# A change to a kernel

A Trainium2 kernel in Tile for eight cores. Each change is traced through the code before it is run; then its result is given, and at the end why.

## The inputs

From the reference program:

~~~python
kernel_name = 'mk_conv_preact_d2_conv_nchw768_32eb48'
~~~

The reference program's inputs, by name, type and shape, before any split over the cores:

~~~text
x: bfloat16 [2, 768, 64, 64]
L0_conv_in_proj_w: bfloat16 [1536, 768]
L0_conv_conv_w: bfloat16 [1536, 1, 3, 3]
L0_conv_conv_b: bfloat16 [1536]
L0_conv_x_proj_w: bfloat16 [56, 1536]
L0_conv_dt_w: bfloat16 [1, 1536, 48]
L0_conv_dt_b: bfloat16 [1, 1536]
L0_conv_A_log: bfloat16 [1, 1536, 4]
L0_conv_D_param: bfloat16 [1, 1536]
L0_conv_ln_g: bfloat16 [1536]
L0_conv_ln_b: bfloat16 [1536]
L0_conv_out_proj_w: bfloat16 [768, 1536]
L1_conv_W_qkv: bfloat16 [768, 768]
L1_conv_W_out: bfloat16 [768, 768]
L1_conv_temp: bfloat16 [12, 1]
~~~

## The kernel

This version passes the check below.

~~~python
import concourse.bass as bass
import concourse.tile as tile
from concourse import mybir
from contextlib import ExitStack
from concourse.libnrt import PhysicalAddress, logical_to_physical_core_id, get_dma_mask_from_physical
from concourse.kernels.custom_comms.operand import DstId, remote_transfer
BF = mybir.dt.bfloat16
F32 = mybir.dt.float32
AF = mybir.ActivationFunctionType
ALU = mybir.AluOpType
AX = mybir.AxisListType
ET = mybir.EngineType
G8 = [list(range(8))]
H = 512
ARMS = 512
NU = 8
TK = 64
GROUPS = [(0, 1), (2, 3), (4, 5), (6,), (7,)]
LAG = 1
LA = 5
def input_shard_spec():
    q = ("core_b", "hbm")
    return {
        "L0_conv_in_proj_w": (q, None),
        "L0_conv_conv_w": (q, None, None, None),
        "L0_conv_conv_b": (q,),
        "L0_conv_x_proj_w": (None, q),
        "L0_conv_dt_w": (None, q, None),
        "L0_conv_dt_b": (None, q),
        "L0_conv_A_log": (None, q, None),
        "L0_conv_D_param": (None, q),
    }
def kernel(tc: tile.TileContext, ins: dict, outs: list) -> None:
    with tc.manual_schedule(engines={ET.PE, ET.Activation, ET.DVE, ET.Pool, ET.SP}):
        body(tc, ins, outs)
def body(tc, ins, outs):
    nc = tc.nc
    PE, V, S, P, SY = nc.tensor, nc.vector, nc.scalar, nc.gpsimd, nc.sync
    x = ins["x"].rearrange("b c h w -> b c (h w)")
    out = outs[0].rearrange("b c h w -> b c (h w)")
    def gather(dst, src, repeat, kind="repeat"):
        with tc.collective(replica_groups=G8, shared_outs=[dst], sems=1) as cc:
            (recv,) = cc.sems
            inc = cc.remote_dma_broadcast_einops(dst, src, remote_sem=recv, **{kind: repeat})
            cc.wait_inc(recv, inc, acquire=[dst])
    es = ExitStack()
    cst = es.enter_context(tc.tile_pool(name="cst", bufs=1))
    wrk = es.enter_context(tc.tile_pool(name="wrk", bufs=2))
    drm = es.enter_context(tc.tile_pool(name="drm", bufs=2, space=bass.MemoryType.DRAM))
    pp = es.enter_context(tc.psum_pool(name="pp", bufs=2))
    def psum(tag, shape=(128, H), dtype=F32):
        return pp.tile(list(shape), dtype, name=tag, tag=tag, bufs={"cv": 3, "ms": 1}.get(tag, 2))
    pid_sy = SY.snap(SY.partition_id())
    bsy = SY.snap(pid_sy // 4)
    inw = wrk.tile([128, 3, 768], BF, name="inw", tag="dgx", bufs=1)
    xtt = wrk.tile([128, 2, 6, H], BF, name="xtt", tag="rep")
    xt = [xtt[:, 0], xtt[:, 1]]
    xk = x.rearrange("b (k p) l -> b p k l", p=128)
    for h in range(2):
        for b in range(2):
            SY.dma_start(out=xt[b][:, 3 * h:3 * h + 3], in_=xk[b, :, 3 * h:3 * h + 3, bass.ds(pid_sy * H, H)])
    def small(shape, src, name, dtype=BF):
        t = cst.tile(shape, dtype, name=name)
        S.dma_start(out=t[:], in_=src)
        return t
    with nc.allow_non_contiguous_dma("small parameter loads"):
        cw_b = small([128, 3, 9], ins["L0_conv_conv_w"].rearrange("(j p) o a b -> p j (o a b)", p=128), "cw_b")
        cb_b = small([128, 3], ins["L0_conv_conv_b"].rearrange("(j p) -> p j", p=128), "cb_b")
        xpw = small([56, 384], ins["L0_conv_x_proj_w"][:, :], "xpw")
        dtw = small([128, 3, 48], ins["L0_conv_dt_w"].rearrange("o (j p) r -> p (o j) r", p=128), "dtw")
        dtb_b = small([128, 3], ins["L0_conv_dt_b"].rearrange("o (j p) -> p (o j)", p=128), "dtb_b")
        al_b = small([128, 3, 4], ins["L0_conv_A_log"].rearrange("o (j p) n -> p (o j) n", p=128), "al_b")
        dp_b = small([128, 3], ins["L0_conv_D_param"].rearrange("o (j p) -> p (o j)", p=128), "dp_b")
        tp_b = small([128, 12], ins["L1_conv_temp"].rearrange("h o -> (h o)").partition_broadcast(128), "tp_b")
    SY.dma_start(out=inw[:], in_=ins["L0_conv_in_proj_w"].rearrange("(j p) c -> p j c", p=128))
    xc = {}
    def load_x(c):
        xc[c] = wrk.tile([128, 6, H], BF, name="xc")
        SY.dma_start(out=xc[c][:], in_=xk[bass.ds(bsy, 1), :, :, c * H:(c + 1) * H].rearrange("b p k l -> p (b k) l"))
    stg = {}
    nt = {}
    def ow_nat(m):
        if m % 2 == 0:
            nt[m // 2] = wrk.tile([128, 2, 1536], BF, name="nat", tag=("Bc", "Bc", "yr")[m // 2])
        stg[m] = nt[m // 2][:, m % 2]
        SY.dma_start(out=stg[m], in_=ins["L0_conv_out_proj_w"][m * 128:(m + 1) * 128, :])
    load_x(0)
    pid_v = V.partition_id()
    bv = V.snap(pid_v // 4)
    pid_t = PE.partition_id()
    bt4 = PE.snap((pid_t // 4) * 4)
    ident = cst.tile([128, 128], BF, name="ident")
    identf = cst.tile([128, 128], F32, name="identf")
    for t in (ident, identf):
        P.memset(t[:], 1.0)
        P.affine_select(out=t[:], in_=t[:], compare_op=ALU.is_equal, fill=0.0, base=0,
                        pattern=[[-1, 128]], channel_multiplier=1)
    def band(shape, pattern, cm, width, val, name, dtype=F32, pool=None):
        t = pool[0].tile(shape, dtype, name=name, **pool[1]) if pool else cst.tile(shape, dtype, name=name)
        P.memset(t[:], val)
        P.affine_select(out=t[:], in_=t[:], compare_op=ALU.is_ge, fill=0.0, base=0,
                        pattern=pattern, channel_multiplier=cm)
        P.affine_select(out=t[:], in_=t[:], compare_op=ALU.is_ge, fill=0.0, base=width - 1,
                        pattern=[[-a, n] for a, n in pattern], channel_multiplier=-cm)
        return t
    eg = band([128, 6, 32], [[128, 6], [-24, 32]], 1, 24, 1.0 / 192.0, "eg")
    egt = band([32, 768], [[1, 768]], -24, 24, 1.0, "egt", BF)
    id64 = cst.tile([128, 64], F32, name="id64")
    P.tensor_tensor(id64[:], identf[:, 0:64], identf[:, 64:128], ALU.add)
    nhalf = cst.tile([128, 4], F32, name="nhalf")
    P.memset(nhalf[:], -0.5)
    def group_affine(mva, n, name):
        st = cst.tile([128, 6, n, 2], F32, name=name + "_s")
        V.tensor_reduce(st[:].rearrange("p k b s -> p (k b s)"), mva[:].rearrange("p r f -> p f r"), AX.X, ALU.add)
        g_ps = psum("ms", [32, n, 2])
        for k in range(6):
            PE.matmul(g_ps[:], eg[:, k, :], st[:, k], start=(k == 0), stop=(k == 5))
        g = cst.tile([32, n, 2], F32, name=name + "_g")
        V.tensor_copy(g[:], g_ps[:])
        v = cst.tile([32, n], F32, name=name + "_v")
        V.tensor_tensor(v[:], g[:, :, 0], g[:, :, 0], ALU.mult)
        V.tensor_tensor(v[:], g[:, :, 1], v[:], ALU.subtract)
        V.tensor_scalar(v[:], v[:], 0.0, 1e-5, ALU.max, ALU.add)
        r = cst.tile([32, n, 2], F32, name=name + "_r")
        P.tensor_tensor(r[:, :, 0], v[:], nhalf[0:32, 0:n], ALU.pow)
        V.scalar_tensor_tensor(r[:, :, 1], g[:, :, 0], -1.0, r[:, :, 0], ALU.mult, ALU.mult)
        r3 = cst.tile([32, 3, 2 * n], BF, name=name + "_r3")
        rf = r[:].rearrange("p b s -> p (b s)")
        V.tensor_copy(r3[:, 0], rf)
        V.tensor_tensor(rf, rf, r3[:, 0], ALU.subtract)
        V.tensor_copy(r3[:, 1], rf)
        V.tensor_tensor(r3[:, 2], rf, r3[:, 1], ALU.subtract)
        o_ps = psum("ms", [128, 6, 2 * n])
        for k in range(6):
            for i in range(3):
                PE.matmul(o_ps[:, k], egt[:, k * 128:(k + 1) * 128], r3[:, i], start=(i == 0), stop=(i == 2))
        o = cst.tile([128, 6, n, 2], F32, name=name + "_o")
        V.tensor_copy(o[:], o_ps[:].rearrange("p k (b s) -> p k b s", s=2))
        return o
    def square_mean(mv, n):
        tmp = wrk.tile([128, 12], F32, name="mtmp")
        V.tensor_tensor(tmp[:, 0:n], mv[:, :, 0], mv[:, :, 0], ALU.mult)
        V.tensor_tensor(mv[:, :, 1], mv[:, :, 1], tmp[:, 0:n], ALU.add)
    mv = cst.tile([128, 12, 2], F32, name="mv")
    nd = 8
    scr = wrk.tile([128, H], BF, name="scr", tag="db", bufs=6)
    for i in range(nd, 12):
        k, b = divmod(i, 2)
        S.activation(scr[:], xt[b][:, k], AF.Copy, scale=1.0 / H, accum_out=mv[:, i, 0:1])
        S.activation(scr[:], xt[b][:, k], AF.Square, scale=float(H) ** -0.5, accum_out=mv[:, i, 1:2])
    bs = cst.tile([128, 8, 6], F32, name="bs")
    for i in range(nd):
        k, b = divmod(i, 2)
        V.bn_stats(bs[:, i], xt[b][:, k])
        V.bn_aggr(mv[:, i], bs[:, i])
    square_mean(mv[:, 0:nd], nd)
    mva = cst.tile([128, 8, 24], F32, name="mva")
    gather(mva[:], mv[:].rearrange("p k s -> p (k s)"), "R p f -> S p R f")
    gate = drm.tile([1, 8], F32, name="gate")
    SY.dma_start(out=gate[:], in_=mva[0:1, :, 0])
    load_x(1)
    gb = wrk.tile([128, 2, 1536], BF, name="gbc", tag="yr")
    stg["g"], stg["b"] = gb[:, 0], gb[:, 1]
    for m in range(2):
        ow_nat(m)
    SY.dma_start(out=stg["g"], in_=ins["L0_conv_ln_g"][:].partition_broadcast(128))
    SY.dma_start(out=stg["b"], in_=ins["L0_conv_ln_b"][:].partition_broadcast(128))
    inT = wrk.tile([128, 6, 384], BF, name="inT", tag="xp", bufs=3)
    for k in range(6):
        tp = psum("ya", [128, 384], BF)
        for j in range(3):
            PE.transpose(tp[:, j * 128:(j + 1) * 128], inw[:, j, k * 128:(k + 1) * 128], ident[:])
        S.copy(inT[:, k], tp[:])
    def to_f32(t, shape, name):
        o = cst.tile(shape, F32, name=name)
        V.tensor_copy(o[:], t[:])
        return o
    cb = to_f32(cb_b, [128, 3], "cb")
    dtb = to_f32(dtb_b, [128, 3], "dtb")
    dp = to_f32(dp_b, [128, 3], "dp")
    dD = cst.tile([128, 3, 128], BF, name="dD")
    id3 = cst.tile([96, 32], F32, name="id3")
    cwr = cst.tile([96, 3, 4, 3], F32, name="cwr")
    for dx in range(3):
        P.tensor_copy(id3[32 * dx:32 * dx + 32], identf[32 * dx:32 * dx + 32, 32 * dx:32 * dx + 32])
        for c in range(4):
            P.tensor_copy(cwr[32 * dx:32 * dx + 32, :, c, :], cw_b[32 * c:32 * c + 32, :, dx:9:3])
    wc = cst.tile([96, 36, 32], BF, name="wc")
    V.tensor_tensor(wc[:], id3[:].unsqueeze(1).broadcast_to([96, 36, 32]),
                    cwr[:].rearrange("p j c d -> p (j c d)").unsqueeze(2).broadcast_to([96, 36, 32]), ALU.mult)
    xpT = cst.tile([128, 3, 56], BF, name="xpT")
    dtT = cst.tile([48, 384], BF, name="dtT")
    tp = psum("ya", [128, 3, 56], BF)
    for j in range(3):
        PE.transpose(tp[:, j], xpw[:, j * 128:(j + 1) * 128], ident[0:56, 0:56])
    S.copy(xpT[:], tp[:])
    tp = psum("ya", [48, 384], BF)
    for j in range(3):
        PE.transpose(tp[:, j * 128:(j + 1) * 128], dtw[:, j], ident[:])
    S.copy(dtT[:], tp[:])
    owT = cst.tile([128, 12, 768], BF, name="owT", tag="owT")
    wb = cst.tile([128, 6], F32, name="wb")
    def ow_prep(m):
        nat = stg[m]
        pr = wrk.tile([128, 1536], BF, name="owp", tag="yb")
        V.scalar_tensor_tensor(pr[:], nat, 1.0, stg["b"], ALU.mult, ALU.mult, accum_out=wb[:, m:m + 1])
        sm = wrk.tile([128, 1], F32, name="owm")
        V.scalar_tensor_tensor(nat, nat, 1.0, stg["g"], ALU.mult, ALU.mult, accum_out=sm[:])
        V.tensor_scalar(sm[:], sm[:], -1.0 / 1536.0, None, ALU.mult)
        V.tensor_scalar(nat, nat, sm[:], None, ALU.add)
    def ow_tr(m):
        for a, b in ((0, 8), (8, 12)):
            tp = psum("cv", [128, b - a, 128], BF)
            for k in range(a, b):
                PE.transpose(tp[:, k - a], stg[m][:, k * 128:(k + 1) * 128], ident[:])
            S.copy(owT[:, a:b, m * 128:(m + 1) * 128], tp[:])
    ga1 = group_affine(mva, 2, "g1")
    own = cst.tile([128, 6, 1, 2], F32, name="own")
    V.tensor_copy(own[:], ga1[:, :, bass.ds(bv, 1), :])
    inS = cst.tile([128, 6, 384], BF, name="inS")
    for k in range(6):
        V.tensor_scalar(inS[:, k], inT[:, k], own[:, k, 0, 0:1], None, ALU.mult)
    tb = cst.tile([128, 6], BF, name="tb")
    V.tensor_copy(tb[:], own[:, :, 0, 1])
    ib = cst.tile([128, 3], F32, name="ib")
    def in_bias():
        ps = psum("ms", [128, 3])
        for j in range(3):
            for k in range(6):
                PE.matmul(ps[:, j:j + 1], inT[:, k, j * 128:(j + 1) * 128], tb[:, k:k + 1], start=(k == 0), stop=(k == 5))
        V.tensor_copy(ib[:], ps[:])
    A = cst.tile([128, 3, 4], F32, name="A")
    xp, rp, u, xd, dgx, de, Bc, xs = {}, {}, {}, {}, {}, {}, {}, {}
    def in_proj(i, j):
        if j == 0:
            xp[i] = wrk.tile([128, 3, 10, 66], BF, name="xp", bufs=3)
            P.memset(xp[i][:, :, :, 0:66:65], 0.0)
            if i == 0:
                P.memset(xp[i][:, :, 0, :], 0.0)
            if i == 7:
                P.memset(xp[i][:, :, 9, :], 0.0)
        ps = psum("mm")
        for k in range(6):
            PE.matmul(ps[:], inS[:, k, j * 128:(j + 1) * 128], xc[i][:, k], start=(k == 0), stop=(k == 5))
        if 0 < i < 6 and j == 2:
            load_x(i + 2)
        def evac():
            S.activation(xp[i][:, j, 1:9, 1:65], ps[:].rearrange("p (a b) -> p a b", b=64),
                         AF.Identity, bias=ib[:, j:j + 1])
            if j == 2 and i > 0:
                if i > 1:
                    P.tensor_copy(xp[i - 1][:, :, 9, 1:65], xp[i][:, :, 1, 1:65])
                P.tensor_copy(xp[i][:, :, 0, 1:65], xp[i - 1][:, :, 8, 1:65])
                if i > 1:
                    spread(i - 1)
                if i == 7:
                    spread(7)
        return evac
    def in_proj_row():
        ps = psum("ms", [128, 3, 64])
        for j in range(3):
            for k in range(6):
                PE.matmul(ps[:, j], inS[:, k, j * 128:(j + 1) * 128], xc[1][:, k, 0:64], start=(k == 0), stop=(k == 5))
        for j in range(3):
            S.activation(xp[0][:, j, 9, 1:65], ps[:, j], AF.Identity, bias=ib[:, j:j + 1])
    def spread(i):
        rp[i] = wrk.tile([96, 3, 4, 660], BF, name="rep")
        for c in range(4):
            src = xp[i][32 * c:32 * c + 32].rearrange("p j a b -> p j (a b)")
            for dx in range(3):
                SY.dma_start(out=rp[i][32 * dx:32 * dx + 32, :, c, 0:658], in_=src[:, :, dx:dx + 658])
    def conv(i, j):
        ps = psum("cv")
        for dy in range(3):
            for c in range(4):
                PE.matmul(ps[32 * c:32 * c + 32].rearrange("p (a b) -> p a b", b=64), wc[:, (4 * j + c) * 3 + dy],
                          rp[i][:, j, c, dy * 66:dy * 66 + 528].rearrange("p (a b) -> p a b", b=66)[:, :, 0:64],
                          start=(dy == 0), stop=(dy == 2), tile_position=(0, 32 * c))
        def evac():
            if j == 0:
                u[i] = wrk.tile([128, 3, H], BF, name="u", bufs=3)
            S.activation(u[i][:, j], ps[:], AF.Silu, bias=cb[:, j:j + 1])
        return evac
    def xproj(i):
        ps = psum("ms", [56, H])
        for j in range(3):
            PE.matmul(ps[:], xpT[:, j], u[i][:, j], start=(j == 0), stop=(j == 2))
        def evac():
            xd[i] = wrk.tile([56, H], BF, name="xd")
            S.copy(xd[i][:], ps[:])
            def send():
                dgx[i] = wrk.tile([56, 8, H], BF, name="dgx", bufs=1)
                gather(dgx[i][:], xd[i][:], "R p f -> S p R f")
            return send
        return evac
    def xsum(i):
        Bc[i] = wrk.tile([128, 8, H], BF, name="Bc")
        ps = psum("ms", [56, H])
        for r in range(4):
            PE.matmul(ps[:], ident[0:56, 0:56], dgx[i][:, bass.ds(bt4 + r, 1), :].rearrange("p o f -> p (o f)"),
                      start=(r == 0), stop=(r == 3))
        def evac():
            xs[i] = wrk.tile([56, H], BF, name="xs")
            S.copy(xs[i][:], ps[:])
            if i == 0:
                return
            bcd = drm.tile([8, H], BF, name="bcd")
            SY.dma_start(out=bcd[:], in_=xs[i][48:56, :])
            for n in range(0, 8, 4):
                SY.dma_start(out=Bc[i][:, n:n + 4], in_=bcd[n:n + 4, :].rearrange("n t -> (n t)").partition_broadcast(128))
        return evac
    def rows0():
        for n in (0, 4, 1, 5, 2, 6, 3, 7):
            ps = psum("mm")
            PE.matmul(ps[:], ident[0:56, 48 + n:49 + n].broadcast_to([56, 128]), xs[0][:], start=True, stop=True)
            V.tensor_copy(Bc[0][:, n], ps[:])
    def dtproj(i):
        ps = [psum("mm"), psum("mm"), psum("ms")]
        for j in range(3):
            PE.matmul(ps[j][:], dtT[:, j * 128:(j + 1) * 128], xs[i][0:48, :], start=True, stop=True)
        def evac():
            de[i] = wrk.tile([128, 3, H], BF, name="de")
            for j in range(3):
                S.activation(de[i][:, j], ps[j][:], AF.Softplus, bias=dtb[:, j:j + 1])
        return evac
    hs = cst.tile([128, 12], F32, name="hs")
    V.memset(hs[:], 0.0)
    steps = [(k, j, n) for k in range(NU) for j in range(3) for n in range(4)]
    NS = len(steps)
    dA, db, hh, gg, dus, ya, yb, yr = {}, {}, {}, {}, {}, {}, {}, {}
    group_of = {k: g for g, ks in enumerate(GROUPS) for k in ks}
    def ahead(s):
        k, j, n = steps[s]
        if n == 0:
            dus[j] = wrk.tile([128, H], BF, name="du")
            V.tensor_tensor(dus[j][:], de[k][:, j], u[k][:, j], ALU.mult)
        dA[s] = wrk.tile([128, H], F32, name="dA", bufs=6)
        S.activation(dA[s][:], de[k][:, j], AF.Exp, scale=A[:, j, n:n + 1])
        db[s] = wrk.tile([128, H], BF, name="db", bufs=6)
        P.tensor_tensor(db[s][:], dus[j][:], Bc[k][:, n], ALU.mult)
    def scan(s):
        k, j, n = steps[s]
        hh[s] = wrk.tile([128, H], BF, name="hh", bufs=3)
        V.tensor_tensor_scan(hh[s][:], dA[s][:], db[s][:], hs[:, 4 * j + n:4 * j + n + 1], ALU.mult, ALU.add)
    def cmul(s):
        k, j, n = steps[s]
        gg[s] = wrk.tile([128, H], BF, name="g", bufs=5)
        V.tensor_tensor(gg[s][:], hh[s][:], Bc[k][:, 4 + n], ALU.mult)
        P.tensor_copy(hs[:, 4 * j + n:4 * j + n + 1], hh[s][:, H - 1:H])
    def yacc(s):
        k, j, n = steps[s]
        if n == 0:
            if j == 0:
                yb[k] = wrk.tile([128, 8, 3, TK], BF, name="yb")
            ya[j] = psum("ya")
            PE.matmul(ya[j][:], dD[:, j], u[k][:, j], start=True, stop=False)
        PE.matmul(ya[j][:], ident[:], gg[s][:], start=False, stop=(n == 3))
        def evac():
            S.copy(yb[k][:, :, j, :], ya[j][:].rearrange("p (s t) -> p s t", t=TK))
            def send():
                g = group_of[k]
                n0 = GROUPS[g].index(k)
                if n0 == 0:
                    yr[g] = wrk.tile([128, 8, 3, TO[g] + 2], BF, name="yr")
                    P.memset(yr[g][:, :, :, TO[g]:TO[g] + 1], 1.0)
                gather(yr[g][:, :, :, n0 * TK:(n0 + 1) * TK], yb[k][:], "R p S c f -> S p R c f", "rearrange")
            return (3 if k < NU - 1 else 0, send) if j == 2 else None
        return evac if n == 3 else None
    xr = cst.tile([128, 6, 2, 512], BF, name="xr")
    def xr_load(k):
        for b in range(2):
            SY.dma_start(out=xr[:, :, b, k * TK:(k + 1) * TK], in_=xk[b, :, :, bass.ds(pid_sy * TK + k * H, TK)])
    NG = len(GROUPS)
    TO = [TK * len(g) for g in GROUPS]
    OFF = [TK * g[0] for g in GROUPS]
    bs2 = cst.tile([128, 6, 2, NG, 6], F32, name="bs2")
    op = {}
    def split(k):
        n = TO[k]
        return [(slice(64 * b, 64 * b + n), 0, (0, 64 * b)) for b in range(2)] if n == 64 else [(slice(0, n), b, (0, 0)) for b in range(2)]
    def op_stats(k):
        n = TO[k]
        nb = 2 if n == 128 else 1
        ps = psum("ms", [128, nb, n + 1])
        for d in range(12):
            for b, (rw, f, pos) in enumerate(split(k)):
                if nb == 1:
                    y = yr[k][:, 4 * b + d // 3, d % 3, :]
                    PE.matmul(ps[rw, f], y[:, 0:n], y[:, 0:n + 1], start=(d == 0), stop=(d == 11), tile_position=pos)
        if nb == 2:
            for b in range(2):
                for d in range(12):
                    y = yr[k][:, 4 * b + d // 3, d % 3, :]
                    PE.matmul(ps[:, b], y[:, 0:n], y[:, 0:n + 1], start=(d == 0), stop=(d == 11))
        def rest():
            sm = wrk.tile([128, 2, 2], F32, name="sm")
            V.tensor_scalar(sm[:, 0:nb, 0], ps[:, :, n], 1.0 / 1536.0, None, ALU.mult)
            for f in range(nb):
                jk = wrk.tile([128, 128], BF, name="jk", bufs=1)
                V.scalar_tensor_tensor(jk[:, 0:n], ps[:, f, 0:n], 1.0 / 1536.0, (identf if nb == 2 else id64)[:], ALU.mult, ALU.mult,
                                       accum_out=sm[:, f, 1:2])
            vv = wrk.tile([128, 2], F32, name="vv")
            V.tensor_tensor(vv[:, 0:nb], sm[:, 0:nb, 0], sm[:, 0:nb, 0], ALU.mult)
            V.tensor_tensor(vv[:, 0:nb], sm[:, 0:nb, 1], vv[:, 0:nb], ALU.subtract)
            V.tensor_scalar(vv[:, 0:nb], vv[:, 0:nb], 0.0, 1e-5, ALU.max, ALU.add)
            op["rs", k] = wrk.tile([128, 2], F32, name="rs")
            P.tensor_tensor(op["rs", k][:, 0:nb], vv[:, 0:nb], nhalf[:, 0:nb], ALU.pow)
        return rest
    def op_mm(k, h, b=None):
        ps = psum("cv", [128, 384])
        sp = split(k)
        for d in range(12):
            for bb in ((0, 1) if b is None else (b,)):
                rw, f, pos = sp[bb]
                y = yr[k][:, 4 * bb + d // 3, d % 3, 0:TO[k]]
                if b is None:
                    PE.matmul(ps[rw], y, owT[:, d, 384 * h:384 * h + 384], start=(d == 0), stop=(d == 11), tile_position=pos)
                else:
                    PE.matmul(ps[:], y, owT[:, d, 384 * h:384 * h + 384], start=(d == 0), stop=(d == 11))
        def rest():
            z = op["z", h, b or 0] = wrk.tile([128, 384], BF, name="z", bufs=4)
            S.activation(z[:], ps[:], AF.Identity, scale=op["rs", k][:, (b or 0):(b or 0) + 1])
        return rest
    def op_tr(k, m):
        n = TO[k]
        nb = 2 if n == 128 else 1
        x1 = xr[:, m, :, OFF[k]:OFF[k] + n]
        ps = psum("cv", [128, 2, n])
        PE.matmul(ps[:], ident[:], x1, start=True, stop=False)
        for b in range(nb):
            PE.matmul(ps[:, b] if nb == 2 else ps[:].rearrange("p b t -> p (b t)"), op["z", m // 3, b][:, 128 * (m % 3):128 * (m % 3) + 128],
                      ident[:], start=False, stop=(b == nb - 1))
        def rest():
            S.activation(x1, ps[:], AF.Identity, bias=wb[:, m:m + 1])
            def stats():
                for b in range(2):
                    V.bn_stats(bs2[:, m, b, k], xr[:, m, b, OFF[k]:OFF[k] + n])
            return 3, stats
        return rest
    late, nat2 = {}, {}
    def late_load(name, m):
        nat2[name, m] = wrk.tile([128, 768], BF, name="nat2", bufs=3)
        SY.dma_start(out=nat2[name, m][:], in_=ins[name][m * 128:(m + 1) * 128, :])
    def late_weights(name, m):
        if m == 0:
            tag, nb = {"L1_conv_W_qkv": ("xc", 2), "L1_conv_W_out": ("xp", 3)}[name]
            late[name] = [wrk.tile([128, 3, 768], BF, name=name + str(h), tag=tag, bufs=nb) for h in range(2)]
        tp = psum("mm", [128, 6, 128], BF)
        for k in range(6):
            PE.transpose(tp[:, k], nat2[name, m][:, k * 128:(k + 1) * 128], ident[:])
        def evac():
            for h in range(2):
                S.copy(late[name][h][:, :, m * 128:(m + 1) * 128], tp[:, 3 * h:3 * h + 3])
        return evac
    def lw(name, k, m):
        return late[name][k // 3][:, k % 3, m * 128:(m + 1) * 128]
    W1, W2 = "L1_conv_W_qkv", "L1_conv_W_out"
    S.activation(A[:], al_b[:], AF.Exp)
    fill = [in_proj(0, 0)]
    in_bias()
    V.tensor_scalar(A[:], A[:], -1.0, None, ALU.mult)
    fill.append(in_proj(0, 1))
    for f in fill:
        f()
    in_proj(0, 2)()
    in_proj_row()
    spread(0)
    load_x(2)
    for m in range(2, 6):
        ow_nat(m)
    for m in range(4):
        ow_prep(m)
    for j in range(3):
        V.tensor_scalar(dD[:, j], ident[:], dp[:, j:j + 1], None, ALU.mult)
    f = [in_proj(1, 0), in_proj(1, 1)]
    for g in f:
        g()
    in_proj(1, 2)()
    f = [conv(0, j) for j in range(3)]
    for g in f:
        g()
    xproj(0)()()
    f = [in_proj(2, 0), in_proj(2, 1)]
    for g in f:
        g()
    in_proj(2, 2)()
    ow_tr(0)
    ow_tr(1)
    xsum(0)()
    f = [conv(1, j) for j in range(3)]
    for g in f:
        g()
    f = dtproj(0)
    f()
    rows0()
    xproj(1)()()
    ow_tr(2)
    ow_tr(3)
    plan, held = {}, []
    def conv_hold(i, j):
        held.append(conv(i, j))
    def at(k, s, fn, *a):
        plan.setdefault((k, s), []).append(lambda: fn(*a))
    for j in range(3):
        at(0, j // 2, in_proj, 3, j)
        at(0, 3, conv_hold, 2, j)
        at(0, 7 + j // 2, in_proj, 4, j)
    at(0, 2, xsum, 1)
    at(0, 4, dtproj, 1)
    at(0, 6, xproj, 2)
    at(0, 8, ow_prep, 4)
    at(0, 9, ow_prep, 5)
    at(0, 10, ow_tr, 4)
    at(0, 11, ow_tr, 5)
    for k in range(1, NU):
        if k + 1 < NU:
            at(k, 0, xsum, k + 1)
            at(k, 2, dtproj, k + 1)
        if k + 2 < NU:
            for j in range(3):
                at(k, j, conv_hold, k + 2, j)
            at(k, 4, xproj, k + 2)
        if k + 4 < NU:
            for j in range(3):
                at(k, (1, 3, 5)[j], in_proj, k + 4, j)
    for g in range(3):
        k = GROUPS[g][-1] + 1
        at(k, 9, op_stats, g)
        for b in range(2):
            at(k, 10 + b, op_mm, g, 0, b)
            at(k + 1, (1 if g == 2 else 7) + b, op_mm, g, 1, b)
        for m in range(3):
            at(k + 1, 0 if g == 2 else 6, op_tr, g, m)
            at(k + 1, 4 if g == 2 else 10, op_tr, g, 3 + m)
    at(7, 9, op_stats, 3)
    at(7, 10, op_mm, 3, 0)
    at(7, 11, op_mm, 3, 1)
    for k in range(NU):
        at(min(k // 2 + 1, 4), 7 + k % 2, xr_load, k)
    order = [(W1, 0), (W1, 1), (W1, 2), (W1, 3), (W1, 4), (W1, 5), (W2, 0), (W2, 1), (W2, 2), (W2, 3), (W2, 4), (W2, 5)]
    when = [(5, 3), (5, 4), (5, 5), (6, 0), (6, 1), (6, 2), (6, 4), (6, 5), (6, 6), (6, 7), (6, 8), (7, 0)]
    for i, (nm, m) in enumerate(order):
        if i < 3:
            at(5, 0, late_load, nm, m)
        at(*when[i], late_weights, nm, m)
        if i + 3 < 12:
            at(*when[i], late_load, *order[i + 3])
    for s in range(LA):
        ahead(s)
    deferred = []
    later = []
    def run(fns):
        for fn in fns:
            d = fn()
            if d:
                deferred.append(d)
    def flush(step=None):
        due = [d for n, d in later if n == 0]
        later[:] = [(n - 1, d) for n, d in later if n > 0]
        for d in due:
            d()
        for d in deferred:
            after = d()
            if after:
                later.append(after if isinstance(after, tuple) else (LAG, after))
        deferred.clear()
    for s in range(NS + 3):
        k, t = divmod(s, 12)
        if s + LA < NS:
            ahead(s + LA)
        flush()
        if s < NS:
            scan(s)
        if 0 <= s - 1 < NS:
            cmul(s - 1)
        if 0 <= s - 3:
            run([lambda: yacc(s - 3)])
        if s < NS or t == 0:
            run(plan.get((k, t), ()))
        if t == (2 if k else 4):
            deferred.extend(held)
            held.clear()
    flush()
    while later:
        flush()
    tail = [op_tr(3, m)() for m in range(6)]
    for n, f in tail:
        f()
    op_stats(4)()
    r = [op_mm(4, h) for h in range(2)]
    for f in r:
        f()
    r = []
    for m in range(6):
        r.append(op_tr(4, m)())
    for n, f in r:
        f()
    hsel = band([12, 768], [[1, 768]], -64, 64, 1.0, "hsel", pool=(wrk, dict(tag="xp", bufs=3)))
    hselb = cst.tile([12, 768], BF, name="hselb")
    P.tensor_copy(hselb[:], hsel[:])
    hmask = band([128, 6, 12], [[128, 6], [-64, 12]], 1, 64, 1.0, "hmask")
    mv2 = cst.tile([128, 12, 2], F32, name="mv2")
    for k in range(6):
        for b in range(2):
            V.bn_aggr(mv2[:, 2 * k + b], bs2[:, k, b].rearrange("p c s -> p (c s)"))
    square_mean(mv2[:], 12)
    mva2 = cst.tile([128, 8, 24], F32, name="mva2")
    gather(mva2[:], mv2[:].rearrange("p k s -> p (k s)"), "R p f -> S p R f")
    ga2 = group_affine(mva2, 2, "g2")
    def blocks(n, tag, **kw):
        t = wrk.tile([128, n, H], BF, name="sb_" + tag, tag=tag, **kw)
        return [t[:, k] for k in range(n)]
    B = [dict(), dict()]
    for b in range(2):
        B[b]["x1"] = [xr[:, k, b] for k in range(6)]
    t0, t1 = blocks(12, "rep"), blocks(12, "rep")
    B[0].update(xn=t0[:6], w=t0[6:], w2=t1[:6], wp=t1[6:])
    B[1].update(xn=blocks(6, "dgx", bufs=1), w=blocks(6, "Bc"), w2=blocks(6, "Bc"), wp=blocks(6, "yr"))
    def sb_norm(b):
        for k in range(6):
            V.tensor_scalar(B[b]["xn"][k], B[b]["x1"][k], ga2[:, k, b, 0:1], ga2[:, k, b, 1:2], ALU.mult, ALU.add)
        B[b]["nsq"] = cst.tile([128, 6], F32, name="nsq%d" % b)
    def sb_qkv(b, m):
        ps = psum(("mm", "cv")[m % 2])
        for k in range(6):
            PE.matmul(ps[:], lw(W1, k, m), B[b]["xn"][k], start=(k == 0), stop=(k == 5))
        S.activation(B[b]["w2"][m], ps[:], AF.Square, accum_out=B[b]["nsq"][:, m:m + 1])
        V.tensor_copy(B[b]["w"][m], ps[:])
    def sb_norms_exchange(b):
        B[b]["nsa"] = cst.tile([128, 8, 6], F32, name="nsa%d" % b)
        gather(B[b]["nsa"][:], B[b]["nsq"][:], "R p f -> S p R f")
    def sb_pi(b):
        inv = wrk.tile([128, 6], F32, name="inv")
        V.tensor_reduce(inv[:], B[b]["nsa"][:].rearrange("p r f -> p f r"), AX.X, ALU.add)
        V.tensor_scalar(inv[:], inv[:], 1e-24, None, ALU.max)
        V.reciprocal(inv[:], inv[:])
        sel = wrk.tile([128, 6, 12], BF, name="sel")
        for k in range(6):
            V.scalar_tensor_tensor(sel[:, k], hmask[:, k], inv[:, k:k + 1], tp_b[:], ALU.mult, ALU.mult)
        lgt = psum("ms", [128, 4, 12])
        for t in range(4):
            for k in range(6):
                PE.matmul(lgt[:, t], B[b]["w2"][k][:, t * 128:(t + 1) * 128], sel[:, k], start=(k == 0), stop=(k == 5))
        mx = wrk.tile([128, 4], F32, name="mx")
        V.tensor_reduce(mx[:], lgt[:], AX.X, ALU.max)
        e = wrk.tile([128, 4, 12], F32, name="e")
        V.tensor_tensor(e[:], lgt[:], mx[:].unsqueeze(2).broadcast_to([128, 4, 12]), ALU.subtract)
        S.activation(e[:], e[:], AF.Exp)
        sx = wrk.tile([128, 4], F32, name="sx")
        V.tensor_reduce(sx[:], e[:], AX.X, ALU.add)
        V.reciprocal(sx[:], sx[:])
        pit = wrk.tile([128, 4, 12], BF, name="pit")
        V.tensor_tensor(pit[:], e[:], sx[:].unsqueeze(2).broadcast_to([128, 4, 12]), ALU.mult)
        tp = psum("ms", [12, 4, 128], BF)
        for t in range(4):
            PE.transpose(tp[:, t], pit[:, t], ident[:])
        pi = wrk.tile([12, H], BF, name="pi")
        pis = wrk.tile([12, 1], F32, name="pis")
        S.activation(pi[:], tp[:].rearrange("h a b -> h (a b)"), AF.Copy, accum_out=pis[:])
        B[b]["pi"], B[b]["pis"] = pi, pis
    def sb_dots(b):
        dots = cst.tile([128, 12], F32, name="dots%d" % b)
        ps = psum("ms", [128, 6])
        for k in range(6):
            PE.matmul(ps[:, k:k + 1], hsel[:, k * 128:(k + 1) * 128], B[b]["pis"][:], start=True, stop=True)
        V.tensor_copy(dots[:, 6:12], ps[:])
        for k in range(6):
            ps = psum("ya")
            PE.matmul(ps[:], hselb[:, k * 128:(k + 1) * 128], B[b]["pi"][:], start=True, stop=True)
            V.tensor_tensor(B[b]["wp"][k], ps[:], B[b]["w"][k], ALU.mult)
            sc = wrk.tile([128, H], BF, name="sc", tag="du")
            V.scalar_tensor_tensor(sc[:], B[b]["wp"][k], 1.0, B[b]["w"][k], ALU.mult, ALU.mult, accum_out=dots[:, k:k + 1])
        B[b]["dta"] = cst.tile([128, 8, 12], F32, name="dta%d" % b)
        gather(B[b]["dta"][:], dots[:], "R p f -> S p R f")
    def sb_attn(b):
        ds = wrk.tile([128, 12], F32, name="ds")
        V.tensor_reduce(ds[:], B[b]["dta"][:].rearrange("p r f -> p f r"), AX.X, ALU.add)
        V.tensor_scalar(ds[:, 6:12], ds[:, 6:12], 1e-8, None, ALU.add)
        V.reciprocal(ds[:, 6:12], ds[:, 6:12])
        V.tensor_tensor(ds[:, 0:6], ds[:, 0:6], ds[:, 6:12], ALU.mult)
        V.tensor_scalar(ds[:, 0:6], ds[:, 0:6], 1.0, -1.0, ALU.add, ALU.mult)
        V.reciprocal(ds[:, 0:6], ds[:, 0:6])
        for k in range(6):
            V.tensor_scalar(B[b]["wp"][k], B[b]["wp"][k], ds[:, k:k + 1], None, ALU.mult)
    def out_blocks(b):
        if b == 0:
            spec = [("rep", 2, 15)] + [("u", 3, 3)] * 3 + [("de", 2, 3)] * 2 + [("yb", 2, 3)] * 2 + [("dA", 6, 2)] * 4 + [("g", 5, 1)] * 4
            pools = [wrk] * len(spec)
        else:
            spec = [("owT", 1, 18), ("rep", 2, 15), ("xc", 2, 6), ("xc", 2, 6), ("dgx", 1, 3)]
            pools = [cst] + [wrk] * 4
        tiles = [p.tile([128, n * H], BF, name="og%d_%d" % (b, i), tag=tg, bufs=nb) for i, (p, (tg, nb, n)) in enumerate(zip(pools, spec))]
        return tiles, [(i, j) for i, (_, _, n) in enumerate(spec) for j in range(n)]
    def sb_outs(b):
        tiles, blocks = out_blocks(b)
        with tc.collective(replica_groups=G8, shared_outs=[o[:] for o in tiles], sems=6, stream="out%d" % b) as cc:
            for m in range(6):
                yield
                mine = blocks[8 * m:8 * m + 8]
                cols = [tiles[i][:, j * H:(j + 1) * H] for i, j in mine]
                ps = psum("mm")
                for k in range(6):
                    PE.matmul(ps[:], lw(W2, k, m), B[b]["wp"][k], start=(k == 0), stop=(k == 5))
                ob = wrk.tile([128, H], BF, name="ob", tag="db", bufs=6)
                V.tensor_tensor(ob[:], ps[:], B[b]["x1"][m], ALU.add)
                runs = []
                for k in range(NU):
                    if runs and mine[k][0] == runs[-1][0]:
                        runs[-1][3] += 1
                    else:
                        runs.append([mine[k][0], mine[k][1], k, 1])
                for i, j, k, n in runs:
                    S.copy(tiles[i][:, j * H:(j + n) * H].rearrange("p (n t) -> p n t", t=H)[:, :, 0:TK],
                           ob[:, k * TK:(k + n) * TK].rearrange("p (n t) -> p n t", t=TK))
                for arm in tc.SwitchCoreId([ET.Pool, ET.SP], n=ARMS):
                    rank = arm.logical % 8
                    home = PhysicalAddress.from_phys(logical_to_physical_core_id(arm.logical - rank, arm.node_id_4, trn_type="TRN2"))
                    if rank == 0:
                        cc.wait_entry_barrier(synchronizes=cols)
                        cc.wait_inc(cc.sems[m], 7 * NU, acquire=cols)
                        for i, j, k, n in runs:
                            SY.dma_start(out=out[b, m * 128:(m + 1) * 128, k * H:(k + n) * H], in_=tiles[i][:, j * H:(j + n) * H])
                        continue
                    mask = get_dma_mask_from_physical(arm.pa.phys, home.phys)
                    lanes = [1 << e for e in range(15, -1, -1) if mask >> e & 1][:NU]
                    cc.remote_dma_fused([
                        remote_transfer(dst_ids=[DstId(rid=home.rid, pnc=home.pnc)], dma_engine_mask=lanes[k], remote_sem=cc.sems[m].sem,
                                        src=ob[:, k * TK:(k + 1) * TK], dst=cols[k][:, rank * TK:(rank + 1) * TK]) for k in range(NU)])
        yield
    sb_norm(0)
    for m in range(6):
        sb_qkv(0, m)
    sb_norms_exchange(0)
    sb_norm(1)
    for m in range(3):
        sb_qkv(1, m)
    sb_pi(0)
    sb_dots(0)
    for m in range(3, 6):
        sb_qkv(1, m)
    sb_norms_exchange(1)
    sb_attn(0)
    it = sb_outs(0)
    for _ in range(4):
        next(it)
    sb_pi(1)
    for _ in range(3):
        next(it)
    for _ in it:
        pass
    sb_dots(1)
    sb_attn(1)
    for _ in sb_outs(1):
        pass
    es.close()
~~~

## The check

Each version is built for the chip and then run in the instruction-level simulator with its race detector on. The run must end, and the outputs must be finite and agree with the reference within bounds. A version can fail by a data race, a semaphore race, a deadlock, NaN or inf, wrong values, a read of memory that it has not written, or a refusal by the build. The simulator fills memory that was never written with NaN and refuses most reads of bytes that still belong to an earlier tile. Tile gives a tile its slot at its first write; tiles of one tag take their slots in the order in which the code first writes them, while other ready work may be reordered; a deadlock over slots is found when the kernel is built. The race detector takes semaphore waits and drains, with what follows from them, as order. Queue order serves between TensorE's matmuls and transposes, except in the row-tile case below; on another engine it does not order a compute instruction's write after an earlier compute instruction's read, whatever the distance. It also counts as data races, when nothing orders them, two engines on one PSUM bank and 32-partition quadrant, reads included; two matmuls from different row tiles of one tiling mode into one bank and quadrant; and two Pool instructions in which different Q7 cores both read or both write the same 16 partitions, the cores being counted from each operand's start partition. A wait on an engine's compute instruction covers its earlier compute instructions. Most reads of SBUF or PSUM bytes last written under another tensor's name are refused, padding included.

## Change 1, to the kernel above

~~~diff
--- before.py
+++ after.py
@@ -16,7 +16,6 @@
 NU = 8
 TK = 64
 GROUPS = [(0, 1), (2, 3), (4, 5), (6,), (7,)]
-LAG = 1
 LA = 5
 def input_shard_spec():
     q = ("core_b", "hbm")
@@ -43,6 +42,18 @@
             (recv,) = cc.sems
             inc = cc.remote_dma_broadcast_einops(dst, src, remote_sem=recv, **{kind: repeat})
             cc.wait_inc(recv, inc, acquire=[dst])
+    sends = []
+    def pump():
+        if sends and not isinstance(sends[0], list):
+            dst, src, kw = sends[0]()
+            cm = tc.collective(replica_groups=G8, shared_outs=[dst], sems=1)
+            sends[0] = [cm, cm.__enter__(), dst, src, kw]
+        elif sends:
+            cm, cc, dst, src, kw = sends.pop(0)
+            (recv,) = cc.sems
+            inc = cc.remote_dma_broadcast_einops(dst, src, remote_sem=recv, **kw)
+            cc.wait_inc(recv, inc, acquire=[dst])
+            cm.__exit__(None, None, None)
     es = ExitStack()
     cst = es.enter_context(tc.tile_pool(name="cst", bufs=1))
     wrk = es.enter_context(tc.tile_pool(name="wrk", bufs=2))
@@ -247,7 +258,7 @@
         def evac():
             S.activation(xp[i][:, j, 1:9, 1:65], ps[:].rearrange("p (a b) -> p a b", b=64),
                          AF.Identity, bias=ib[:, j:j + 1])
-            if j == 2 and i > 0:
+            def halo():
                 if i > 1:
                     P.tensor_copy(xp[i - 1][:, :, 9, 1:65], xp[i][:, :, 1, 1:65])
                 P.tensor_copy(xp[i][:, :, 0, 1:65], xp[i - 1][:, :, 8, 1:65])
@@ -255,6 +266,7 @@
                     spread(i - 1)
                 if i == 7:
                     spread(7)
+            return (1, halo) if j == 2 and i > 0 else None
         return evac
     def in_proj_row():
         ps = psum("ms", [128, 3, 64])
@@ -268,7 +280,7 @@
         for c in range(4):
             src = xp[i][32 * c:32 * c + 32].rearrange("p j a b -> p j (a b)")
             for dx in range(3):
-                SY.dma_start(out=rp[i][32 * dx:32 * dx + 32, :, c, 0:658], in_=src[:, :, dx:dx + 658])
+                (S if i < 2 and c % 2 else SY).dma_start(out=rp[i][32 * dx:32 * dx + 32, :, c, 0:658], in_=src[:, :, dx:dx + 658])
     def conv(i, j):
         ps = psum("cv")
         for dy in range(3):
@@ -290,11 +302,10 @@
             S.copy(xd[i][:], ps[:])
             def send():
                 dgx[i] = wrk.tile([56, 8, H], BF, name="dgx", bufs=1)
-                gather(dgx[i][:], xd[i][:], "R p f -> S p R f")
-            return send
+                return dgx[i][:], xd[i][:], dict(repeat="R p f -> S p R f")
+            sends.append(send)
         return evac
     def xsum(i):
-        Bc[i] = wrk.tile([128, 8, H], BF, name="Bc")
         ps = psum("ms", [56, H])
         for r in range(4):
             PE.matmul(ps[:], ident[0:56, 0:56], dgx[i][:, bass.ds(bt4 + r, 1), :].rearrange("p o f -> p (o f)"),
@@ -304,12 +315,14 @@
             S.copy(xs[i][:], ps[:])
             if i == 0:
                 return
+            Bc[i] = wrk.tile([128, 8, H], BF, name="Bc")
             bcd = drm.tile([8, H], BF, name="bcd")
             SY.dma_start(out=bcd[:], in_=xs[i][48:56, :])
             for n in range(0, 8, 4):
                 SY.dma_start(out=Bc[i][:, n:n + 4], in_=bcd[n:n + 4, :].rearrange("n t -> (n t)").partition_broadcast(128))
         return evac
     def rows0():
+        Bc[0] = wrk.tile([128, 8, H], BF, name="Bc")
         for n in (0, 4, 1, 5, 2, 6, 3, 7):
             ps = psum("mm")
             PE.matmul(ps[:], ident[0:56, 48 + n:49 + n].broadcast_to([56, 128]), xs[0][:], start=True, stop=True)
@@ -363,8 +376,8 @@
                 if n0 == 0:
                     yr[g] = wrk.tile([128, 8, 3, TO[g] + 2], BF, name="yr")
                     P.memset(yr[g][:, :, :, TO[g]:TO[g] + 1], 1.0)
-                gather(yr[g][:, :, :, n0 * TK:(n0 + 1) * TK], yb[k][:], "R p S c f -> S p R c f", "rearrange")
-            return (3 if k < NU - 1 else 0, send) if j == 2 else None
+                return yr[g][:, :, :, n0 * TK:(n0 + 1) * TK], yb[k][:], dict(rearrange="R p S c f -> S p R c f")
+            return (4 if k < 6 else 0, lambda: sends.append(send)) if j == 2 else None
         return evac if n == 3 else None
     xr = cst.tile([128, 6, 2, 512], BF, name="xr")
     def xr_load(k):
@@ -475,27 +488,23 @@
     f = [in_proj(1, 0), in_proj(1, 1)]
     for g in f:
         g()
-    in_proj(1, 2)()
+    in_proj(1, 2)()[1]()
     f = [conv(0, j) for j in range(3)]
     for g in f:
         g()
-    xproj(0)()()
+    xproj(0)()
+    pump()
+    pump()
     f = [in_proj(2, 0), in_proj(2, 1)]
     for g in f:
         g()
-    in_proj(2, 2)()
+    in_proj(2, 2)()[1]()
+    xsum(0)()
+    f = dtproj(0)
+    f()
     ow_tr(0)
     ow_tr(1)
-    xsum(0)()
-    f = [conv(1, j) for j in range(3)]
-    for g in f:
-        g()
-    f = dtproj(0)
-    f()
     rows0()
-    xproj(1)()()
-    ow_tr(2)
-    ow_tr(3)
     plan, held = {}, []
     def conv_hold(i, j):
         held.append(conv(i, j))
@@ -503,35 +512,42 @@
         plan.setdefault((k, s), []).append(lambda: fn(*a))
     for j in range(3):
         at(0, j // 2, in_proj, 3, j)
-        at(0, 3, conv_hold, 2, j)
-        at(0, 7 + j // 2, in_proj, 4, j)
-    at(0, 2, xsum, 1)
-    at(0, 4, dtproj, 1)
-    at(0, 6, xproj, 2)
+        at(0, 1, conv, 1, j)
+        at(0, 8, conv_hold, 2, j)
+        at(0, 9 + j // 2, in_proj, 4, j)
+    at(0, 3, xproj, 1)
+    at(0, 4, ow_tr, 2)
+    at(0, 5, ow_tr, 3)
+    at(0, 7, xsum, 1)
+    at(0, 9, dtproj, 1)
     at(0, 8, ow_prep, 4)
     at(0, 9, ow_prep, 5)
-    at(0, 10, ow_tr, 4)
-    at(0, 11, ow_tr, 5)
+    at(0, 11, xproj, 2)
+    at(0, 11, ow_tr, 4)
+    at(1, 0, ow_tr, 5)
+    shift = {1: 4, 2: 1}
     for k in range(1, NU):
+        h = shift.get(k, 0)
         if k + 1 < NU:
-            at(k, 0, xsum, k + 1)
-            at(k, 2, dtproj, k + 1)
+            at(k, h, xsum, k + 1)
+            at(k, h + 2, dtproj, k + 1)
         if k + 2 < NU:
             for j in range(3):
-                at(k, j, conv_hold, k + 2, j)
-            at(k, 4, xproj, k + 2)
+                at(k, h + j, conv_hold, k + 2, j)
+            at(k, h + 4, xproj, k + 2)
         if k + 4 < NU:
             for j in range(3):
                 at(k, (1, 3, 5)[j], in_proj, k + 4, j)
     for g in range(3):
         k = GROUPS[g][-1] + 1
-        at(k, 9, op_stats, g)
+        o = 0 if g == 2 else 6
+        at(k, 11, op_stats, g)
         for b in range(2):
-            at(k, 10 + b, op_mm, g, 0, b)
-            at(k + 1, (1 if g == 2 else 7) + b, op_mm, g, 1, b)
+            at(k + 1, o + b, op_mm, g, 0, b)
+            at(k + 1, o + 2 + 2 * b, op_mm, g, 1, b)
         for m in range(3):
-            at(k + 1, 0 if g == 2 else 6, op_tr, g, m)
-            at(k + 1, 4 if g == 2 else 10, op_tr, g, 3 + m)
+            at(k + 1, o + 3, op_tr, g, m)
+            at(k + 1 + (o + 6) // 12, (o + 6) % 12, op_tr, g, 3 + m)
     at(7, 9, op_stats, 3)
     at(7, 10, op_mm, 3, 0)
     at(7, 11, op_mm, 3, 1)
@@ -545,30 +561,31 @@
         at(*when[i], late_weights, nm, m)
         if i + 3 < 12:
             at(*when[i], late_load, *order[i + 3])
-    for s in range(LA):
-        ahead(s)
-    deferred = []
-    later = []
+    deferred, later, nxt = [], [], [0]
     def run(fns):
         for fn in fns:
             d = fn()
             if d:
                 deferred.append(d)
-    def flush(step=None):
+    def flush():
         due = [d for n, d in later if n == 0]
         later[:] = [(n - 1, d) for n, d in later if n > 0]
-        for d in due:
-            d()
-        for d in deferred:
+        for d in due + deferred:
             after = d()
             if after:
-                later.append(after if isinstance(after, tuple) else (LAG, after))
+                later.append(after)
         deferred.clear()
+        pump()
+    def run_ahead(upto):
+        while nxt[0] <= min(upto, NS - 1) and steps[nxt[0]][0] in de:
+            ahead(nxt[0])
+            nxt[0] += 1
+    run_ahead(LA - 1)
     for s in range(NS + 3):
         k, t = divmod(s, 12)
-        if s + LA < NS:
-            ahead(s + LA)
+        run_ahead(s + LA)
         flush()
+        run_ahead(s)
         if s < NS:
             scan(s)
         if 0 <= s - 1 < NS:
@@ -577,11 +594,10 @@
             run([lambda: yacc(s - 3)])
         if s < NS or t == 0:
             run(plan.get((k, t), ()))
-        if t == (2 if k else 4):
+        if t == (shift.get(k, 0) if k else 7) + 2:
             deferred.extend(held)
             held.clear()
-    flush()
-    while later:
+    while deferred or later or sends:
         flush()
     tail = [op_tr(3, m)() for m in range(6)]
     for n, f in tail:
~~~

### Trace

1. Hunks in order.
 - `LAG` goes. `sends`/`pump()` split a gather: one pump allocates and enters the collective, the next sends, waits and exits.
 - `in_proj`'s Pool copies and `spread` become `halo`, returned as `(1, halo)`; buffers xp (3 slots), rep (2).
 - `spread` for i<2 puts odd c on the ACT DMA queue.
 - `xproj` and `yacc` queue their sends; tags dgx (1 slot), yr (2), yb (2).
 - `Bc[i]` is allocated in `xsum`'s evac or in `rows0`.
 - Prologue: conv(1), xproj(1), ow_tr(2) and ow_tr(3) leave; xsum(0)/dtproj(0) come before ow_tr(0).
 - Plan: k=0 is retimed, `shift` moves k=1 by 4 and k=2 by 1, and the op_* steps move; PSUM tags mm (2), cv (3), ms (1).
 - Loop: `run_ahead` gated on `de`, `flush` ends with `pump()`, held is released at new steps, and the drain covers `sends`.

2. Return values. Does anything unpack wrongly? The `in_proj` evac gives `(1, halo)`, and the prologue calls `in_proj(1, 2)()[1]()`, index 1 being halo. `in_proj(0,2)()` gives None. In `flush`, `after` is a tuple or None: `yacc` gives `(4 or 0, lambda)`, whose append returns None, and `op_tr` gives `(3, stats)`. No bare callable remains, so dropping LAG is closed. An item with n falls due n+1 flushes later.

3. Prologue reads. `xproj(0)(); pump(); pump()` enters and completes the dgx[0] gather before `xsum(0)()`. xs[0] is set by that evac, and `dtproj(0)` sets de[0]. Bc[0] is first written in `rows0`. Its tag held nt[0] and nt[1]; `ow_tr(0)` and `ow_tr(1)`, the last readers of nt[0], precede it. Bc[1] then needs nt[1]: `at(0, 4, ow_tr, 2)` and `at(0, 5, ow_tr, 3)` precede the write at flush 8.

4. k=0, first trips. conv(1) sits at s=1, with evacs in flush 2 giving u[1]. xproj(1) at 3 has its evac in flush 4, where the same flush's pump enters; flush 5 sends. xsum(1) at 7 reads dgx[1], already acquired. Its evac in flush 8 sets xs[1], dtproj(1) at 9 reads it, and flush 10 sets de[1]. `run_ahead` stalls at 12 from s=7 to s=10; at s=11 it issues ahead(12..16). Live dA then are 11..16, six of six slots. Scan(12) finds its operands.

5. Question: can mm stall for ever at s=9? The list there is in_proj(4,0), in_proj(4,1), dtproj(1) (mm, mm, ms), then ow_prep(5). Four mm tiles meet two slots before any evac is traced. PE stops at dtproj's first matmul until ACT's evac of (4,0). In flush 10 the deferred order is evac (4,0), evac (4,1), dtproj, conv(2). The first two need only earlier PE matmuls and Pool's memset of xp[4], so ACT advances and the slots free: no cycle. At s=27 dtproj(3), conv(4,2) and in_proj(6,1) meet; three mm tiles, with dtproj's evac first in flush 28. This closes likewise.

6. cv. conv(2) holds three from s=8; held is extended at t=9, evac in flush 10, and ow_tr(4) comes at 11. k=1: conv(3) at 16, 17, 18, released after t=6. k=2: conv(4) at 25, 26, 27, after t=3. Trouble candidate: (4,0), s=48. Group 0 has k=2, o=6, so its second `op_tr` triple lands at (3+1, 0), where `conv_hold(6, 0)` was placed first. Order: xsum(5), conv(6,0), op_tr 3, 4, 5: four cv tiles for three slots, and conv(6,0) is not evacuated until flush 51.

7. If the fourth tile had to take conv(6,0)'s slot, ACT would wait at op_tr 5's `rest` in flush 49, ahead of conv's evac: a cycle. Must it? Slots come from a free pool, so any released one serves. The printed schedule shows the same need: tag yb holds yb[0] (written at flush 7, sent around s=20), then owp for m=4 and m=5 at s=8 and 9; the third tile can only reuse owp 4's slot. Here op_tr 3's `rest` precedes op_tr 5's on ACT in flush 49 and frees one. conv(6,1) at 49 and conv(6,2) at 50 then fit. Group 1's second triple is at (6,0), where no conv exists; group 2's is at (7,6).

8. Pump traffic: are gathers sent before their reads, one open at a time?
 - dgx[2]: evac 12, enter 12, send 13; xsum(2) at 16.
 - yb[0]: evac 15, due 20, enter 20, send 21. dgx[3]: queued at 21, enter 22, send 23; xsum(3) at 25.
 - dgx[4]: 30/31, read at 36. yb[1]: due 32, 32/33; op_stats(0) at 35.
 - dgx[5]: 41/42, read at 48. yb[2]: 44/45. dgx[6]: 53/54, read at 60. yb[3]: 56/57; op_stats(1) at 59.
 - dgx[7]: 65/66, read at 72. yb[4]: 68/69. yb[5]: 80/81; op_stats(2) at 83.
 - yb[6]: delay 0, 88/89; op_stats(3) at 93.
 - yb[7]: evac, enter and send in the closing `while deferred or later or sends`, before `op_stats(4)`.
 Each dgx[i] enters after xsum(i-1) (22 against 16, 30 against 25). yr[2] at 68 follows op_mm(0,1,1) at 46; yr[3] at 88 follows group 1's last at 70; yr[4] follows group 2's last at 88. `P.memset` of yr's extra column runs in `send()`, before the collective is entered.

9. Halo and rep. in_proj(3,2) at s=1: evac 2, halo 4, spread(2) before conv(2) at 8. in_proj(4,2) at 10: halo 13, spread(3) before conv(3) at 16. in_proj(5,2) at 17: halo 20, before conv(4) at 25. in_proj(6,2) at 29: halo 32, before conv(5) at 36. in_proj(7,2) at 41: halo 44, spread(6) and spread(7). rp[7] needs rp[5], read through 38. xp[5]'s memset at 13 needs xp[2], spread at 4; xp[6]'s at 25 needs xp[3], spread at 13.

10. Other lifetimes. u[3] at flush 19 needs u[0], last read by yacc(8) at 11; u[4] at 28 needs u[1], read to 23. Bc[2] at 17 follows cmul(11) at 12; Bc[3] at 26 follows cmul(23) at 24. de[2] at 19 follows ahead(23) at 18. ms uses are one per step, each evacuated at the next flush: 35 op_stats, rest in flush 36, then xsum(4).

11. op chain: z(0,b) is written in flushes o+1 and o+2, op_tr at o+3; z(1,1) in flush o+5, second op_tr at o+6. rs comes from op_stats' rest one flush after t=11, before op_mm's rest. xr_load precedes each.

12. ACT-queue spreads. The c values write disjoint columns of rp, and a plain DMA from ACT is legal as HWDGE. The Trainium skill warns that DMA completion is not FIFO per issuer; ordering to conv rests on Tile's semaphores for each DMA, not on queue order.

13. Weighing. No read before its gather, no KeyError, no slot cycle survived. The riskiest point is op_tr 5's cv slot at (4,0), closed by `S.activation(x1, ps[:], AF.Identity, bias=wb[:, m:m + 1])` for op_tr 3 coming earlier on ACT. The residual risk is the collective held open across other work, whose builder internals are not printed; `sb_outs` likewise yields inside one. A pass is expected.

Verdict before the run: it passes the check (chance of passing: 81 in 100).

### Result

The version passed the check.

## Why change 1 passed

A near version read memory that it had not written, or went out of bounds:

~~~text
concourse.bass_interp.WorkerFailure: Worker process crashed during simulation: 1 (exit code 1), 2 (exit code 1), 3 (exit code 1), 4 (exit code 1), 5 (exit code 1), 6 (exit code 1), 7 (exit code 1), 8 (exit code 1)
Worker 1 raised RuntimeError: Attempt to read data for sbuf tensor dgx_864 (id: 125) accessed memory that's potentially conflicting with
- dgx_531 (line 304, id: 74)
(The other workers' errors are in this exception's `raised`, and on stderr.)
~~~

From that version to this one:

~~~diff
--- before.py
+++ after.py
@@ -304,5 +304,5 @@
                 dgx[i] = wrk.tile([56, 8, H], BF, name="dgx", bufs=1)
                 return dgx[i][:], xd[i][:], dict(repeat="R p f -> S p R f")
-            return 0, lambda: sends.append(send)
+            sends.append(send)
         return evac
     def xsum(i):
@@ -493,5 +493,5 @@
     for g in f:
         g()
-    xproj(0)()[1]()
+    xproj(0)()
     pump()
     pump()
@@ -514,14 +514,14 @@
         at(0, j // 2, in_proj, 3, j)
         at(0, 1, conv, 1, j)
-        at(0, 7, conv_hold, 2, j)
+        at(0, 8, conv_hold, 2, j)
         at(0, 9 + j // 2, in_proj, 4, j)
     at(0, 3, xproj, 1)
     at(0, 4, ow_tr, 2)
     at(0, 5, ow_tr, 3)
-    at(0, 6, xsum, 1)
-    at(0, 8, dtproj, 1)
+    at(0, 7, xsum, 1)
+    at(0, 9, dtproj, 1)
     at(0, 8, ow_prep, 4)
     at(0, 9, ow_prep, 5)
-    at(0, 10, xproj, 2)
+    at(0, 11, xproj, 2)
     at(0, 11, ow_tr, 4)
     at(1, 0, ow_tr, 5)
@@ -569,5 +569,4 @@
                 deferred.append(d)
     def flush():
-        pump()
         due = [d for n, d in later if n == 0]
         later[:] = [(n - 1, d) for n, d in later if n > 0]
@@ -577,4 +576,5 @@
                 later.append(after)
         deferred.clear()
+        pump()
     def run_ahead(upto):
         while nxt[0] <= min(upto, NS - 1) and steps[nxt[0]][0] in de:
@@ -595,5 +595,5 @@
         if s < NS or t == 0:
             run(plan.get((k, t), ()))
-        if t == (shift.get(k, 0) if k else 6) + 2:
+        if t == (shift.get(k, 0) if k else 7) + 2:
             deferred.extend(held)
             held.clear()
~~~

The near version broke at the gather of `dgx[1]` against `xsum(1)`, because `pump()` now sends one flush after it allocates the tile.

- **This version:** `at(0, 3, xproj, 1)` puts the evac in flush 4. There `sends.append(send)` runs directly, and the `pump()` now closing that flush allocates `dgx[1]` and enters. Flush 5 sends and declares `acquire=[dst]`. `at(0, 7, xsum, 1)` reads two steps later.
- **Near version:** `return 0, lambda: sends.append(send)` appended only in flush 5, after that flush's `pump()` at its top. Flush 6 allocated `dgx[1]`, flush 7 would have sent, and `at(0, 6, xsum, 1)` traced its read between the two. Nothing had yet written the tile, and the single `dgx` slot still held the previous gather.

That fits the message: `dgx_864` read memory conflicting with `dgx_531`. They are likely `dgx[1]` and `dgx[0]`; the message gives no indices.

The rule comes from the check: most reads of bytes that still belong to an earlier tile are refused. `cc.wait_inc` holds no engine by itself: this core's reads and writes of the `acquire=` buffers that come after it in the code wait for the count.

Later rounds are no tighter: `dgx[2]` is sent in flush 13 and read at 16, and `dgx[3]` is sent in flush 23 and read at 25, again two steps. The `cv` slots at s=48 hold too, because the `rest` of `op_tr` 3, which comes before that of `op_tr` 5 on ACT, frees the slot for which `op_tr` 5 waits.

On a chip. No chip run of this version is shown, and a pass in the simulator leaves that open.

The trace in hindsight. The forecast was right. Step 4 decided it: evac in flush 4, entry at its end, "flush 5 sends", `xsum(1)` at 7. Step 8 carries the same count through the later gathers, and its numbers recount. Step 10 does not name the reader that binds `de[2]`: with two slots it takes the slot of `de[0]`, last read by `ahead(11)` at s=6. Step 7's doubt about the fourth `cv` tile at s=48 is settled: the build found no slot cycle, as its freed-slot argument said. Step 13's doubt about the unprinted collective internals is settled for this build and simulator run only. Step 13 named the `cv` slot as the riskiest point; the near version broke at the gather that step 4 had closed.

To carry over. When a gather is split into a deferred allocate-and-enter and a later send, count the flushes from producer to send for the first round, and check that the consumer's read is traced after the send, not merely after the allocation.
